# A change to a kernel

A Trainium2 kernel in Tile. Each change is traced through the code before it is run; then its result is given, and at the end why.

## The inputs

The reference program's inputs, by name, type and shape:

~~~text
x: float32 [8, 512, 512]
ctx_2048: float32 [8, 64, 512]
mask_BxS2_ik0: int32 [8, 64]
g_xattn: float32 [1]
g_ffn: float32 [1]
L0_xattn_Wq: float32 [512, 512]
L0_xattn_bq: float32 [512]
L0_xattn_Wk: float32 [512, 512]
L0_xattn_bk: float32 [512]
L0_xattn_Wv: float32 [512, 512]
L0_xattn_bv: float32 [512]
L0_xattn_Wo: float32 [512, 512]
L0_xattn_bo: float32 [512]
L0_xattn_ln_gamma: float32 [512]
L0_xattn_ln_beta: float32 [512]
L0_xattn_residual_scale: float32 []
L0_ffn_gate_w: float32 [2048, 512]
L0_ffn_gate_b: float32 [2048]
L0_ffn_val_w: float32 [2048, 512]
L0_ffn_val_b: float32 [2048]
L0_ffn_out_w: float32 [512, 2048]
L0_ffn_out_b: float32 [512]
~~~

## The kernel

This version passes the check below. Parts that the changes do not touch are left out, as marked.

~~~python
import math
from contextlib import ExitStack
import concourse.bass as bass
import concourse.tile as tile
from concourse import mybir
from concourse.masks import make_identity
from concourse._compat import with_exitstack
F32 = mybir.dt.float32
BF16 = mybir.dt.bfloat16
I32 = mybir.dt.int32
U8 = mybir.dt.uint8
AF = mybir.ActivationFunctionType
ALU = mybir.AluOpType
AX = mybir.AxisListType
P = 128
# ... lines 16 to 22 left out
def common_path(
# ... lines 24 to 42 left out
    gate_w: bass.AP,
    val_w: bass.AP,
    gv_rows: bass.AP,
    out_w: bass.AP,
    out_b: bass.AP,
    out: bass.AP,
):
    nc = tc.nc
    NT, D = x.shape
    T, B = mask.shape
    S = NT // B
    F = gate_w.shape[1]
    NH = 16
    HD = D // NH
    DC = D // P
    FC = F // P
    ST = S // P
    CT = B * T // P
    NW = 512
    ROWS = 32
    rsqrt_hd = 1.0 / max(math.sqrt(HD), 1e-8)
    assert D == NW and HD == 32 and T == 64 and DC == 4 and ST == 4 and F == 4 * NW
# ... lines 65 to 77 left out
    const = ctx.enter_context(tc.tile_pool(name="const", bufs=1))
    xpool = ctx.enter_context(tc.tile_pool(name="xpool", bufs=1))
    work = ctx.enter_context(tc.tile_pool(name="work", bufs=1))
    psum = ctx.enter_context(tc.tile_pool(name="psum", bufs=4, space=bass.MemoryType.PSUM))
    psum4 = ctx.enter_context(tc.tile_pool(name="psum4", bufs=4, space=bass.MemoryType.PSUM))
    dram = ctx.enter_context(tc.tile_pool(name="dram", bufs=2, space=bass.MemoryType.DRAM))
# ... lines 84 to 105 left out
    for c in range(DC):
        nc.sync.dma_start(out=cT_in[c], in_=cxT[c * P : (c + 1) * P, :])
        nc.sync.dma_start(out=wk_sb[c], in_=wk[c * P : (c + 1) * P, :])
    bk_sb = const.tile([P, DC], F32, name="bk_sb")
    nc.sync.dma_start(out=bk_sb, in_=bk)
    xt = {}
# ... lines 112 to 118 stand in the diff
    for hh in range(2):
        nc.sync.dma_start(out=mask_i[hh * T : (hh + 1) * T, :], in_=mask)
    scal = const.tile([P, 3], F32, name="scal")
    for i, v in enumerate((g_xattn, g_ffn, rs_in)):
        bcast(v, scal[:, i : i + 1])
    nc.sync.dma_start(out=wv_sb, in_=wv.rearrange("(c p) o -> p c o", p=P))
# ... lines 125 to 131 left out
    bet_bc = const.tile([P, D], F32, name="bet_bc")
    bcast(ln_beta, bet_bc)
    bo_bc = const.tile([P, D], F32, name="bo_bc")
    ob_bc = const.tile([P, D], F32, name="ob_bc")
# ... lines 136 to 138 left out
    most = const.tile([P, B], F32, name="most")
    def constants():
        nc.vector.tensor_copy(attend_f, mask_i)
        nc.vector.tensor_scalar(attend_f, attend_f, 0.5, None, ALU.is_gt)
        nc.vector.tensor_scalar(esc, attend_f, rsqrt_hd, None, ALU.mult)
        nc.vector.tensor_scalar(esh, attend_f, 50.0, -50.0, ALU.mult, ALU.add)
# ... lines 145 to 150 stand in the diff
        ps = bank()
        nc.tensor.matmul(ps[:, 0:B], ones, attend_f, start=True, stop=True)
        nc.vector.tensor_scalar(most, ps[:, 0:B], 0.5, 1e21, ALU.is_lt, ALU.mult)
        nc.vector.tensor_scalar(most, most, 1e9, None, ALU.add)
    tg = const.tile([P, 2], F32, name="tg")
    rs = const.tile([P, 2], F32, name="rs")
# ... lines 157 to 159 left out
    def rsqrt(dst, var, n=1):
        nc.vector.tensor_scalar(dst, var, EPS, None, ALU.add)
        nc.gpsimd.tensor_tensor(dst, dst, mhalf[:, :n], ALU.pow)
    st_ = {}
    def ln1_stats(b, *ts):
        if b >= B:
            return
        if 0 in ts:
            mv = work.tile([P, ST, 2], F32, tag="ln1_mv", name="ln1_mv", bufs=2)
            rstd = work.tile([P, ST], F32, tag="ln1_r", name="ln1_r", bufs=2)
            st_[b, "ln1"] = mv, rstd
        mv, rstd = st_[b, "ln1"]
        for t in ts:
            st = work.tile([P, 6], F32, tag="ln1_st", name="ln1_st", bufs=2)
            nc.vector.bn_stats(st, xt[b * ST + t])
# ... lines 175 to 180 stand in the diff
        mv, rstd = st_[b, "ln1"]
        for t in ts:
            src = xt[b * ST + t]
            hs = work.tile([P, D], F32, tag="hs", name="hs", bufs=2)
# ... lines 185 to 192 stand in the diff
        if 0 in ts:
            st_[b, "hT"] = work.tile([P, DC, S], F32, tag="hT", name="hT")
        for t in ts:
            hs = st_[b, "hs", t]
            ps = bank()
            for c in range(DC):
                nc.tensor.transpose(ps[:, c * P : (c + 1) * P], hs[:, c * P : (c + 1) * P], ident)
            nc.scalar.copy(
                st_[b, "hT"][:, :, t * P : (t + 1) * P], ps.rearrange("p (c t) -> p c t", c=DC)
            )
    def queries(b, o):
        if b >= B:
            return
        hT = st_[b, "hT"]
        ps = bank()
        for c in range(DC):
            nc.tensor.matmul(
                ps, wq_sb[:, c, o * P : (o + 1) * P], hT[:, c, :],
                start=(c == 0), stop=(c == DC - 1),
            )
        qT = work.tile([P, S], F32, tag="qT", name="qT", bufs=DC)
        nc.scalar.activation(qT, ps, AF.Identity, bias=bq_sb[:, o : o + 1])
        st_[b, "qT", o] = qT
    def pair_up(b):
        src = vtok[(b % 2) * T : (b % 2 + 1) * T, b // 2, :].rearrange(
            "p (a e j r d) -> p e r a j d", e=2, j=2, r=2, d=HD
        )
        for q in range(2):
            dst = vx[b % 2][q * T : (q + 1) * T].rearrange("p (a e) j d -> p e a j d", e=2)
            for e in range(2):
                nc.gpsimd.tensor_copy(dst[:, e], src[:, e, q ^ e])
    def scores(b, a, pool, tag, prpool=work, prtag="prob"):
        banks = [pool.tile([P, NW], F32, tag=tag, name=tag) for _ in range(4)]
        for e in range(2):
            o = 2 * a + e
            for r, ps in enumerate(banks):
                rows = slice(r * HD, (r + 1) * HD)
                q = r % 2 ^ e
                nc.tensor.matmul(
                    ps[q * T : (q + 1) * T, :],
                    kT[rows, o, b * T : (b + 1) * T], st_[b, "qT", o][rows, :],
                    start=True, stop=True,
                )
        prs = []
        for ps in banks:
            pr = prpool.tile([P, S], F32, tag=prtag, name=prtag, bufs=4)
            nc.scalar.activation(
                pr, ps, AF.Exp, scale=esc[:, b : b + 1], bias=esh[:, b : b + 1]
            )
            prs.append(pr)
        st_[b, "pr", a] = prs
    def sums(b, a):
        banks = bank(), bank()
        for q, ps in enumerate(banks):
            for r, pr in enumerate(st_[b, "pr", a]):
                rows = slice(q * T, (q + 1) * T)
                nc.tensor.matmul(
                    ps[r * HD : (r + 1) * HD, :], ones[rows, :HD], pr[rows, :],
                    start=True, stop=True,
                )
        den = work.tile([P, 2, S], F32, tag="den", name="den", bufs=1)
        for q, ps in enumerate(banks):
            nc.scalar.copy(den[:, q, :], ps)
        rows = dram.tile([4, 2 * S], F32, tag="rows", name="rows")
        nc.sync.dma_start(out=rows, in_=den[0:P:HD].rearrange("r q n -> r (q n)"))
        dense = work.tile([P, S // 16], F32, tag="dense", name="dense", bufs=2)
        nc.sync.dma_start(out=dense, in_=rows.rearrange("r (c n) -> (r c) n", n=S // 16))
        st_[b, "dense", a] = dense
    def spread(b, a):
        if a == 0:
            st_[b, "rden"] = work.tile([P, 2, S // 16], F32, tag="rden", name="rden", bufs=2)
        rden = st_[b, "rden"][:, a, :]
        nc.vector.reciprocal(rden, st_[b, "dense", a])
        over = dram.tile([4, 2, S], F32, tag="over", name="over")
        nc.sync.dma_start(
            out=over.rearrange("r q s -> r (q s)").rearrange("r (c n) -> (r c) n", n=S // 16),
            in_=rden,
        )
        R = work.tile([P, 2, S], F32, tag="R", name="R", bufs=1)
        for r in range(4):
            nc.sync.dma_start(
                out=R[r * HD : (r + 1) * HD], in_=over[r].partition_broadcast(HD)
            )
        st_[b, "R", a] = R
    def values(b, a):
        prs, R = st_[b, "pr", a], st_[b, "R", a]
        banks = bank(), bank()
        for e in range(2):
            for r in range(4):
                q = r % 2 ^ e
                rows = slice(q * T, (q + 1) * T)
                nc.tensor.matmul(
                    banks[q][r * HD : (r + 1) * HD, :],
                    vx[b % 2][rows, 2 * a + e, r // 2, :], prs[r][rows, :],
                    start=True, stop=True,
                )
        for q, ps in enumerate(banks):
            cT = work.tile([P, S], F32, tag="cT", name="cT", bufs=DC)
            nc.vector.tensor_tensor(cT, ps, R[:, q, :], ALU.mult)
            st_[b, "cT", 2 * a + q] = cT
    def check_sums(b):
        r = st_[b, "rden"].rearrange("p a n -> p (a n)")
        ok = work.tile([P, 2 * S // 16], F32, tag="ok", name="ok", bufs=1)
        nc.vector.tensor_scalar(ok, r, most[:, b : b + 1], None, ALU.is_le)
        nc.vector.scalar_tensor_tensor(
            ok, r, 2e-22, ok, ALU.is_ge, ALU.mult, accum_out=nok[:, b : b + 1]
        )
    def project_out(b, t):
        mv = mvall[:, b * ST + t, :]
        ps = bank()
        for c in range(DC):
            nc.tensor.matmul(
                ps, st_[b, "cT", c][:, t * P : (t + 1) * P], wo_sb[:, c, :],
                start=(c == 0), stop=(c == DC - 1),
            )
        if t == 0:
            st_[b, "d"] = work.tile([P, ST, D], F32, tag="d", name="d")
        d = st_[b, "d"][:, t, :]
        nc.vector.tensor_tensor(d, ps, bo_bc, ALU.add)
        st = work.tile([P, 6], F32, tag="lnd_st", name="lnd_st", bufs=2)
        nc.vector.bn_stats(st, d)
        nc.vector.bn_aggr(mv, st)
        nc.vector.scalar_tensor_tensor(d, d, mv[:, 0:1], gam_bc, ALU.subtract, ALU.mult)
    def add_delta(b):
        a = work.tile([P, ST], F32, tag="lnd_a", name="lnd_a", bufs=2)
        nc.vector.tensor_scalar(
            a, mvall[:, b * ST : (b + 1) * ST, 1], rs[:, 1:2], None, ALU.mult
        )
        rsqrt(a, a, ST)
        nc.vector.tensor_scalar(a, a, rs[:, 0:1], None, ALU.mult)
        for t in range(ST):
            xs = xt[b * ST + t]
            nc.vector.scalar_tensor_tensor(
                xs, st_[b, "d"][:, t, :], a[:, t : t + 1], xs, ALU.mult, ALU.add
            )
    def verdict():
# ... lines 329 to 331 left out
        nc.vector.tensor_reduce(chk[:, 0:1], ok, AX.X, ALU.min)
        for i, t in enumerate((mvall.rearrange("p t s -> p (t s)"), ksum)):
            fin = work.tile([P, t.shape[1]], F32, tag=f"fin{i}", name=f"fin{i}")
            nc.vector.tensor_scalar(fin, t, 0.0, 0.0, ALU.mult, ALU.is_equal)
            nc.vector.tensor_reduce(chk[:, i + 1 : i + 2], fin, AX.X, ALU.min)
        nc.vector.tensor_reduce(chk[:, 3:4], chk[:, 0:3], AX.X, ALU.add)
# ... lines 338 to 341 left out
        nc.tensor.matmul(ps[:, 0:1], ones, st_["chk"][:, 3:4], start=True, stop=True)
        nc.vector.tensor_copy(bad, ps[:, 0:1])
    FP8 = mybir.dt.float8e4
    weights = {}
    gw = const.tile([P, 3], F32, name="gw")
# ... lines 347 to 367 stand in the diff
        )
    def mean(i, name):
        _, half, acc = st_[name]
        tot = stage.tile([P, 1], F32, tag="tot", name="tot", bufs=2)
        nc.vector.tensor_reduce(tot, acc, AX.X, ALU.add)
        ps = bank()
        nc.tensor.matmul(ps[:, 0:1], ones, tot, start=True, stop=True)
        g = gw[:, i : i + 1]
        nc.vector.tensor_scalar(g, ps[:, 0:1], 1.0 / (F * D), 1e-5, ALU.mult, ALU.max)
        nc.vector.tensor_scalar(half[:, 0:1], g, 0.5, None, ALU.mult)
        nc.vector.tensor_scalar(half[:, 1:2], g, -0.5, None, ALU.mult)
        nc.vector.reciprocal(half[:, 2:3], g)
    def ternary(name, q, rounded):
        part, half, _ = st_[name]
        flat = weights[name].rearrange("p c n -> p (c n)").rearrange("p (q m) -> p q m", q=DC)
        if rounded:
            w = part[q]
            nc.scalar.activation(w, w, AF.Identity, scale=half[:, 2:3], bias=magic)
            nc.scalar.activation(flat[:, q, :], w, AF.Sign, bias=nmagic, saturate=False)
            return
        neg = stage.tile([P, F], BF16, tag="wneg", name="wneg")
        nc.vector.tensor_scalar(neg, part[q], half[:, 1:2], None, ALU.is_lt)
        nc.vector.scalar_tensor_tensor(
            flat[:, q, :], part[q], half[:, 0:1], neg, ALU.is_gt, ALU.subtract, saturate=False
        )
    brow = const.tile([4 * ROWS, 2, NW], BF16, name="brow")
    def bias_load():
# ... lines 395 to 426 stand in the diff
        if step == 0:
            mv = work.tile([P, ST, 2], F32, tag="ln2_mv", name="ln2_mv", bufs=2)
            rstd = work.tile([P, ST], F32, tag="ln2_r", name="ln2_r", bufs=2)
            nm = work.tile([P, ST], F32, tag="ln2_n", name="ln2_n", bufs=2)
            gx = work.tile([P, ST], F32, tag="x_g", name="x_g", bufs=2)
            st_[b, "ln2"] = mv, rstd, nm, gx
        mv, rstd, nm, gx = st_[b, "ln2"]
        if step < 2:
            for i in range(2 * step, 2 * step + 2):
                st = work.tile([P, 6], F32, tag="ln2_st", name="ln2_st", bufs=2)
                nc.vector.bn_stats(st, xt[b * ST + i])
# ... lines 438 to 442 left out
        if step == 2:
            for i in range(ST):
                xs = xt[b * ST + i]
                h2 = fp.tile([P, D], F32, tag="h2", name="h2", bufs=ST + 1)
                nc.scalar.activation(h2, xs, AF.Identity, bias=nm[:, i : i + 1])
                nc.gpsimd.tensor_tensor(xs, xs, ob_bc, ALU.add)
                st_[b, "h2", i] = h2
            return
        if step < 5:
            for i in range(2 * step - 6, 2 * step - 4):
                nc.vector.tensor_reduce(
                    gx[:, i : i + 1], st_[b, "h2", i], AX.X, ALU.max, apply_absolute_value=True
# ... lines 455 to 458 left out
        s = fp.tile([P, ST], F32, tag="x_s", name="x_s", bufs=2)
        nc.vector.reciprocal(s, gx)
        nc.vector.tensor_tensor(rstd, rstd, s, ALU.mult)
        sgv = fp.tile([P, 2, ST], F32, tag="sgv", name="sgv", bufs=2)
        for i in range(2):
            nc.vector.tensor_scalar(sgv[:, i, :], gx, unit[:, i : i + 1], None, ALU.mult)
        ub = fp.tile([P, ST, 3], BF16, tag="ub", name="ub", bufs=2)
        ur = fp.tile([P, ST], F32, tag="ur", name="ur", bufs=2)
        nc.vector.tensor_copy(ub[:, :, 0], s)
        nc.vector.tensor_tensor(ur, s, ub[:, :, 0], ALU.subtract)
        nc.vector.tensor_copy(ub[:, :, 1], ur)
        nc.vector.tensor_tensor(ub[:, :, 2], ur, ub[:, :, 1], ALU.subtract)
        for r in range(4):
            nc.gpsimd.tensor_copy(
                u[:, :, r * ROWS : r * ROWS + 9].rearrange("p g (j i) -> p g j i", i=3),
                ub.unsqueeze(3).to_broadcast([P, ST, 3, 3]),
            )
        uT = fp.tile([P, ST, P], BF16, tag="uT", name="uT", bufs=2)
        nc.sync.dma_start_transpose(out=uT, in_=u.rearrange("p g k -> p (g k)"))
        st_[b, "in"] = rstd, sgv, uT
    def ffn_in(b, i):
        h2, s = st_[b, "h2", i], st_[b, "in"][0]
        nc.scalar.activation(h2, h2, AF.Identity, scale=s[:, i : i + 1], bias=magic)
        xq = fp.tile([P, D], BF16, tag="xq", name="xq", bufs=2)
        nc.vector.tensor_scalar(xq, h2, MAGIC, None, ALU.subtract)
        xqT = fp.tile([P, DC, P], BF16, tag="xqT", name="xqT", bufs=2)
# ... lines 485 to 487 left out
    def ffn_mid(b, i, jj, pool=psum4, tag="four"):
        xqT, sgv, uT = st_[b, "xqT", i], *st_[b, "in"][1:]
        if jj == 0:
            st_[b, "h", i] = fp.tile([P, F], F32, tag="h", name="h", bufs=2)
        h = st_[b, "h", i]
        four = [pool.tile([P, NW], F32, tag=tag, name=tag) for _ in range(4)]
        for r, ps in enumerate(four):
            rows = slice(r * ROWS, (r + 1) * ROWS)
            nc.tensor.matmul(ps, uT[rows, i, :], brow[rows, jj, :], start=True, stop=False)
        for r, ps in enumerate(four):
            cols = slice((2 * jj + r // 2) * NW, (2 * jj + r // 2 + 1) * NW)
            w = weights["val" if r % 2 else "gate"]
# ... lines 500 to 503 left out
        for k in range(2):
            cols = slice((2 * jj + k) * NW, (2 * jj + k + 1) * NW)
            gate = fp.tile([P, NW], F32, tag="gate", name="gate", bufs=3)
            nc.scalar.activation(gate, four[2 * k], AF.Silu, scale=sgv[:, 0, i : i + 1])
            nc.vector.scalar_tensor_tensor(
                h[:, cols], four[2 * k + 1], sgv[:, 1, i : i + 1], gate, ALU.mult, ALU.mult
            )
    def ffn_quant(b, i):
        h = st_[b, "h", i]
        gx = fp.tile([P, 1], F32, tag="h_g", name="h_g", bufs=4)
        nc.vector.tensor_reduce(gx, h, AX.X, ALU.max, apply_absolute_value=True)
        nc.vector.tensor_scalar(gx, gx, 1e-5, 1.0 / QMAX, ALU.max, ALU.mult)
        s = fp.tile([P, 1], F32, tag="h_s", name="h_s", bufs=4)
        nc.vector.reciprocal(s, gx)
        so = fp.tile([P, 1], F32, tag="so", name="so", bufs=4)
# ... lines 519 to 521 left out
    def ffn_quant2(b, i):
        h, s = st_[b, "h", i], st_[b, "h_s", i]
        for half in range(2):
            cols = slice(half * F // 2, (half + 1) * F // 2)
            hq = fp.tile([P, F // 2], BF16, tag="hq", name="hq", bufs=2)
            nc.scalar.activation(h[:, cols], h[:, cols], AF.Identity, scale=s, bias=magic)
            nc.vector.tensor_scalar(hq, h[:, cols], MAGIC, None, ALU.subtract)
            late = b * ST + i - (B - 2) * ST
            pool, tag, bufs = (work, "prob", 4) if late > 0 and late % 3 else (fp, "hqT", 2)
            hqT = pool.tile([P, FC // 2, P], BF16, tag=tag, name="hqT", bufs=bufs)
            nc.sync.dma_start_transpose(out=hqT, in_=hq)
            st_[b, "hqT", i, half] = hqT
    def ffn_out(b, i):
        t = b * ST + i
        ps = bank()
        for c in range(FC):
            hqT = st_[b, "hqT", i, c // (FC // 2)]
            nc.tensor.matmul(
                ps, hqT[:, c % (FC // 2), :], weights["out"][:, c, :],
                start=(c == 0), stop=(c == FC - 1),
            )
        o = fp.tile([P, D], F32, tag="o", name="o", bufs=2)
        nc.vector.scalar_tensor_tensor(o, ps, st_[b, "so", i], xt[t], ALU.mult, ALU.add)
# ... lines 545 to 556 stand in the diff
            nc.tensor.matmul(
# ... lines 558 to 572 stand in the diff
            nc.tensor.matmul(
                ps, cT_in[c][:, t * P : (t + 1) * P], wv_sb[:, c, :],
                start=(c == 0), stop=(c == DC - 1),
            )
        nc.vector.tensor_tensor(vtok[:, t, :], ps, bv_bc, ALU.add)
        magnitude("gate", t)
    for r in range(4):
        src = wo.rearrange("(c g p) n -> g p c n", g=4, p=HD)[r]
        dst = wo_sb[r * HD : (r + 1) * HD]
        if r % 2 == 0:
            nc.sync.dma_start(out=dst, in_=src)
            continue
# ... lines 585 to 594 stand in the diff
        if done[name] < len(tiles):
            part(*tiles[done[name]])
            done[name] += 1
    def tile_in():
        take("in", ffn_in)
    def tile_mid(half, *home):
        ffn_mid(*tiles[done["mid"]], half, *home)
        done["mid"] += half
    def tile_max():
        take("max", ffn_quant)
    def tile_quant():
# ... lines 606 to 705 stand in the diff
        ln1_stats(b + 1, 3)
        add_delta(b - 1)
        tile_quant()
        tile_mid(0)
        tile_in()
        sums(b, 0)
        if b > 2:
            queries(b, 2)
        ln1(b + 1, 0, 1)
        ffn_stats(b - 1, 0)
        if b > 2:
            queries(b, 3)
        ffn_stats(b - 1, 1)
        tile_mid(1)
        spread(b, 0)
        ln1_turn(b + 1, 0, 1)
        ln1(b + 1, 2, 3)
        tile_max()
        tile_out()
        load_x((b + 2) * ST)
        tile_quant()
        values(b, 0)
        ln1_turn(b + 1, 2, 3)
        tile_mid(0)
        ffn_stats(b - 1, 2)
        scores(b, 1, psum, "bank")
        ffn_stats(b - 1, 3)
        tile_in()
        tile_mid(1)
        sums(b, 1)
        ffn_stats(b - 1, 4)
        queries(b + 1, 0)
        tile_max()
        tile_out()
        load_x((b + 2) * ST + 1)
        tile_quant()
        ffn_stats(b - 1, 5)
        tile_mid(0)
        spread(b, 1)
        queries(b + 1, 1)
        tile_in()
        tile_mid(1)
        ln1_stats(b + 2, 0)
        tile_max()
        tile_out()
        load_x((b + 2) * ST + 2)
        tile_quant()
        values(b, 1)
        tile_mid(0)
        ln1_stats(b + 2, 1)
        if b + 1 < B:
            pair_up(b + 1)
        project_out(b, 0)
        tile_in()
        project_out(b, 1)
        tile_out()
        load_x((b + 2) * ST + 3)
        project_out(b, 2)
        check_sums(b)
# ... lines 765 to 772 stand in the diff
    tile_max()
    late(0)
    tile_quant()
    tile_in()
    late(1)
    add_delta(B - 1)
# ... lines 779 to 781 left out
    late(0)
    tile_in()
    ffn_stats(B - 1, 0)
    ffn_stats(B - 1, 1)
    late(1)
    ffn_stats(B - 1, 2)
    tile_max()
    tile_quant()
    ffn_stats(B - 1, 3)
    late(0)
    ffn_stats(B - 1, 4)
    late(1)
    ffn_stats(B - 1, 5)
# ... lines 795 to 799 left out
    for i in range(ST):
        late(0)
        tile_in()
        late(1)
# ... lines 804 to 814 left out
def general_path(
# ... lines 816 to 833 left out
    gate_w: bass.AP,
    gate_b: bass.AP,
    val_w: bass.AP,
    val_b: bass.AP,
    out_w: bass.AP,
    out_b: bass.AP,
    out: bass.AP,
):
    nc = tc.nc
    NT, D = x.shape
    T, B = mask.shape
    S = NT // B
    F = gate_b.shape[0]
    NH = 16
    HD = D // NH
    DC = D // P
    FC = F // P
    ST = S // P
    NTILE = NT // P
    CT = B * T // P
    NW = 512
# ... lines 855 to 857 left out
    const = ctx.enter_context(tc.tile_pool(name="const", bufs=1))
# ... lines 859 to 874 left out
    xt = [
        x_lo.tile([P, D], F32, tag=f"x{i}", name=f"x{i}") for i in range(N_LO * ST)
    ]
    def load_x(b):
        for t in range(b * ST, (b + 1) * ST):
            nc.sync.dma_start(out=xt[t], in_=x[t * P : (t + 1) * P, :])
    def rsqrt(dst, var, n=1):
        nc.vector.tensor_scalar(dst, var, EPS, None, ALU.add)
        nc.gpsimd.tensor_tensor(dst, dst, mhalf[:, :n], ALU.pow)
    def nan_to_num(dst, src, pool):
        neg = pool.tile([P, D], F32, tag="clean_neg", name="clean_neg")
        fin = pool.tile([P, D], U8, tag="clean_fin", name="clean_fin")
        nc.vector.tensor_scalar(dst, src, FLT_MAX, LIM, ALU.is_gt, ALU.mult)
        nc.vector.tensor_scalar(neg, src, -FLT_MAX, -LIM, ALU.is_lt, ALU.mult)
        nc.vector.tensor_tensor(dst, dst, neg, ALU.add)
        nc.vector.tensor_scalar(fin, src, 0.0, 0.0, ALU.mult, ALU.is_equal)
        nc.vector.copy_predicated(dst, fin, src)
    attn = ExitStack()
    apool = attn.enter_context(tc.tile_pool(name="apool", bufs=1))
    work = attn.enter_context(tc.tile_pool(name="work", bufs=1))
# ... lines 895 to 908 left out
    load_x(0)
# ... lines 910 to 929 left out
    bet_bc = apool.tile([P, D], F32, name="bet_bc")
    bcast(ln_beta, bet_bc)
# ... lines 932 to 936 left out
    nc.vector.tensor_scalar(hi, hi, -bound, None, ALU.add)
    tg = const.tile([P, 2], F32, name="tg")
    nc.scalar.activation(tg, scal[:, 0:2], AF.Tanh)
# ... lines 940 to 942 left out
    nc.vector.tensor_scalar(gam_bc, gam_bc, tg[:, 0:1], None, ALU.mult)
    nc.vector.tensor_scalar(bet_bc, bet_bc, tg[:, 0:1], None, ALU.mult)
    def layernorm_stats(src, tag):
        st = work.tile([P, 6], F32, tag=f"{tag}_st", name=f"{tag}_st", bufs=2)
        nc.vector.bn_stats(st, src)
# ... lines 948 to 950 left out
    def ln1(b):
        hT = work.tile([P, DC, S], F32, tag="T8", name="hT")
        for t in range(ST):
            src = xt[b * ST + t]
            mv = layernorm_stats(src, "ln1")
            rstd = work.tile([P, 1], F32, tag="ln1_r", name="ln1_r", bufs=4)
            rsqrt(rstd, mv[:, 1:2])
            hs = work.tile([P, D], F32, tag="hs", name="hs", bufs=2)
            nc.vector.tensor_scalar(hs, src, mv[:, 0:1], rstd, ALU.subtract, ALU.mult)
            nc.gpsimd.tensor_tensor(src, src, bet_bc, ALU.add)
            ps = bank()
            for c in range(DC):
                nc.tensor.transpose(ps[:, c * P : (c + 1) * P], hs[:, c * P : (c + 1) * P], ident)
            nc.scalar.copy(
                hT[:, :, t * P : (t + 1) * P], ps.rearrange("p (c t) -> p c t", c=DC)
            )
        return hT
    def queries(hT):
        qT = work.tile([P, DC, S], F32, tag="qT", name="qT")
        for o in range(DC):
            ps = bank()
            for c in range(DC):
                nc.tensor.matmul(
                    ps, wq_sb[:, c, o * P : (o + 1) * P], hT[:, c, :],
                    start=(c == 0), stop=(c == DC - 1),
                )
            raw = work.tile([P, S], F32, tag="raw", name="q_raw", bufs=2)
            nc.scalar.activation(raw, ps, AF.Identity, bias=bq_sb[:, o : o + 1])
            nan_to_num(qT[:, o, :], raw, work)
        return qT
    def pair_up(b):
        for h in range(P // HD):
            rows = slice(h * HD, (h + 1) * HD)
            nc.gpsimd.tensor_copy(
                kp[rows, :, (h % 2) * T : (h % 2 + 1) * T], kT[rows, :, b * T : (b + 1) * T]
            )
        src = vtok[(b % 2) * T : (b % 2 + 1) * T, b // 2, :].rearrange(
            "p (n h d) -> p n h d", h=2, d=HD
        )
        for hh in range(2):
            nc.scalar.copy(vp[hh * T : (hh + 1) * T, :, hh, 0:HD], src[:, :, hh, :])
    def attend(b, qT):
        ctok = work.tile([P, ST, D], F32, tag="ctok", name="ctok")
        for o in range(DC):
            pr = work.tile([P, 2, S], F32, tag="prob", name="prob", bufs=2)
            for j in range(2):
                rows = slice(j * 2 * HD, (j + 1) * 2 * HD)
                ps = bank()
                nc.tensor.matmul(ps, kp[rows, o, :], qT[rows, o, :], start=True, stop=True)
# ... lines 1000 to 1002 left out
            for half in range(2):
                ps = bank()
                pc = ps[:, : 4 * 2 * (HD + 1)].rearrange("p (t n d) -> p t n d", t=2, d=HD + 1)
                for i in range(2):
                    t = half * 2 + i
# ... lines 1008 to 1015 left out
                nc.vector.reciprocal(rden, pc[:, :, :, HD : HD + 1])
                nc.vector.tensor_tensor(
                    ctok[:, half * 2 : half * 2 + 2, o * P : (o + 1) * P].rearrange(
# ... lines 1019 to 1037 left out
    def project_out(b, cT):
        for t in range(ST):
            ps = bank()
            for c in range(DC):
                nc.tensor.matmul(
                    ps, cT[:, c, t * P : (t + 1) * P], wo_sb[:, c, :],
                    start=(c == 0), stop=(c == DC - 1),
                )
            raw = work.tile([P, D], F32, tag="raw", name="d_raw", bufs=2)
            nc.vector.tensor_tensor(raw, ps, bo_bc, ALU.add)
            d = work.tile([P, D], F32, tag="d", name="d", bufs=2)
            nan_to_num(d, raw, work)
            mv = layernorm_stats(d, "lnd")
            a = work.tile([P, 1], F32, tag="lnd_a", name="lnd_a", bufs=4)
            nc.vector.tensor_scalar(a, mv[:, 1:2], rs[:, 1:2], None, ALU.mult)
            rsqrt(a, a)
            nc.vector.tensor_scalar(a, a, rs[:, 0:1], None, ALU.mult)
            nc.vector.scalar_tensor_tensor(d, d, mv[:, 0:1], gam_bc, ALU.subtract, ALU.mult)
            xs = xt[b * ST + t]
            nc.vector.scalar_tensor_tensor(xs, d, a, xs, ALU.mult, ALU.add)
    weights = {}
    gw = const.tile([P, 3], F32, name="gw")
    def ternary(i, name, w, chunks):
        dst = wtern.tile([P, chunks, F * DC // chunks], BF16, name=f"{name}_tern")
        weights[name] = dst
        per = chunks // DC
        flat = dst.rearrange("p c n -> p (c n)").rearrange("p (q m) -> p q m", q=DC)
        part = []
        acc = stage.tile([P, DC], F32, tag="acc", name="acc", bufs=2)
        for q in range(DC):
            raw = stage.tile([P, F], F32, tag="wraw", name="wraw", bufs=DC)
            nc.sync.dma_start(
                out=raw.rearrange("p (c n) -> p c n", c=per),
                in_=w[q * per * P : (q + 1) * per * P, :].rearrange("(c p) n -> p c n", p=P),
            )
            nc.scalar.activation(flat[:, q, :], raw, AF.Abs, accum_out=acc[:, q : q + 1])
            part.append(raw)
        tot = stage.tile([P, 1], F32, tag="tot", name="tot", bufs=2)
        nc.vector.tensor_reduce(tot, acc, AX.X, ALU.add)
        ps = bank()
        nc.tensor.matmul(ps[:, 0:1], ones, tot, start=True, stop=True)
        g = gw[:, i : i + 1]
        nc.vector.tensor_scalar(g, ps[:, 0:1], 1.0 / (F * D), 1e-5, ALU.mult, ALU.max)
        half = stage.tile([P, 2], F32, tag="half", name="half", bufs=2)
        nc.vector.tensor_scalar(half[:, 0:1], g, 0.5, None, ALU.mult)
        nc.vector.tensor_scalar(half[:, 1:2], g, -0.5, None, ALU.mult)
        for q in range(DC):
            neg = stage.tile([P, F], BF16, tag="wneg", name="wneg", bufs=1)
            nc.vector.tensor_scalar(neg, part[q], half[:, 1:2], None, ALU.is_lt)
            nc.vector.scalar_tensor_tensor(
                flat[:, q, :], part[q], half[:, 0:1], neg, ALU.is_gt, ALU.subtract
# ... lines 1089 to 1098 left out
    for o in range(DC):
# ... lines 1100 to 1105 left out
        raw = work.tile([P, D], F32, tag="raw", name="k_raw", bufs=2)
        nc.scalar.activation(raw, ps, AF.Identity, bias=bk_sb[:, o : o + 1])
        nan_to_num(kT[:, o, :], raw, work)
    for t in range(CT):
# ... lines 1110 to 1115 left out
        raw = work.tile([P, D], F32, tag="raw", name="v_raw", bufs=2)
        nc.vector.tensor_tensor(raw, ps, bv_bc, ALU.add)
        nan_to_num(vtok[:, t, :], raw, work)
    kv.close()
    staging = ExitStack()
    stage = staging.enter_context(tc.tile_pool(name="stage", bufs=1, side="right"))
    for b in range(B):
        if b == N_LO - 1:
            staging.close()
            x_hi = ctx.enter_context(tc.tile_pool(name="x_hi", bufs=1, side="right"))
            for i in range(N_LO * ST, NTILE):
                xt.append(x_hi.tile([P, D], F32, tag=f"x{i}", name=f"x{i}"))
        if b + 1 < B:
            load_x(b + 1)
        if b == 0:
            hT = ln1(0)
        pair_up(b)
        qT = queries(hT)
        if b == 0:
            ternary(0, "gate", gate_w, DC)
        ctok = attend(b, qT)
        if b == 0:
            ternary(1, "val", val_w, DC)
        cT = ctx_T(ctok)
        project_out(b, cT)
        if b == 1:
            ternary(2, "out", out_w, FC)
        if b + 1 < B:
            hT = ln1(b + 1)
    attn.close()
    fp = ctx.enter_context(tc.tile_pool(name="fp", bufs=1))
    gb_bc = fp.tile([P, F], F32, name="gb_bc")
    bcast(gate_b, gb_bc)
    vb_bc = fp.tile([P, F], F32, name="vb_bc")
    bcast(val_b, vb_bc)
    ob_bc = fp.tile([P, D], F32, name="ob_bc")
    bcast(out_b, ob_bc)
    nc.vector.tensor_scalar(ob_bc, ob_bc, tg[:, 1:2], None, ALU.mult)
    unit = fp.tile([P, 3], F32, name="unit")
    nc.vector.tensor_scalar(unit, gw, 1.0 / QMAX, None, ALU.mult)
    nc.vector.tensor_scalar(unit[:, 2:3], unit[:, 2:3], tg[:, 1:2], None, ALU.mult)
    wg, wv_t, wo_t = weights["gate"], weights["val"], weights["out"]
    def scale_of(src, tag):
        gx = fp.tile([P, 1], F32, tag=f"{tag}_g", name=f"{tag}_g", bufs=4)
        nc.vector.tensor_reduce(gx, src, AX.X, ALU.max, apply_absolute_value=True)
        nc.vector.tensor_scalar(gx, gx, 1e-5, None, ALU.max)
        s = fp.tile([P, 1], F32, tag=f"{tag}_s", name=f"{tag}_s", bufs=4)
        nc.vector.reciprocal(s, gx)
        nc.vector.tensor_scalar(s, s, QMAX, None, ALU.mult)
        return gx, s
    def ffn_in(t):
        xs = xt[t]
        st = fp.tile([P, 6], F32, tag="ln2_st", name="ln2_st", bufs=2)
        nc.vector.bn_stats(st, xs)
        mv = fp.tile([P, 2], F32, tag="ln2_mv", name="ln2_mv", bufs=2)
        nc.vector.bn_aggr(mv, st)
        rstd = fp.tile([P, 1], F32, tag="ln2_r", name="ln2_r", bufs=2)
        rsqrt(rstd, mv[:, 1:2])
        h2 = fp.tile([P, D], F32, tag="h2", name="h2", bufs=2)
        nc.vector.tensor_scalar(h2, xs, mv[:, 0:1], rstd, ALU.subtract, ALU.mult)
        nc.gpsimd.tensor_tensor(xs, xs, ob_bc, ALU.add)
        gx, s = scale_of(h2, "x")
        sgv = fp.tile([P, 2], F32, tag="sgv", name="sgv", bufs=4)
        nc.vector.tensor_scalar(sgv, unit[:, 0:2], gx, None, ALU.mult)
        nc.vector.tensor_scalar(h2, h2, s, MAGIC, ALU.mult, ALU.add)
        xq = fp.tile([P, D], BF16, tag="xq", name="xq", bufs=2)
        nc.vector.tensor_scalar(xq, h2, MAGIC, None, ALU.subtract)
# ... lines 1183 to 1188 left out
    def ffn_mid(xqT, sgv):
        h = fp.tile([P, F], F32, tag="h", name="h", bufs=3)
        for j in range(F // NW):
# ... lines 1192 to 1202 left out
            val = fp.tile([P, NW], F32, tag="val", name="val", bufs=4)
# ... lines 1204 to 1247 left out
):
    nc = tc.nc
    with tc.tile_pool(name="flag", bufs=1) as flag:
# ... lines 1251 to 1260 left out
):
# ... lines 1262 to 1265 left out
    B, S, D = x.shape
# ... lines 1267 to 1273 left out
    def rows_of(*biases):
        rows = np.zeros((2, len(biases), 32, 2, 512), np.float32)
# ... lines 1276 to 1316 left out
~~~

## The check

Each version is built for the chip and then run in the instruction-level simulator with its race detector on. The run must end, and the outputs must be finite and agree with the reference within bounds. A version can fail by a data race, a semaphore race, a deadlock, NaN or inf, wrong values, a read of memory that it has not written, or a refusal by the build. The simulator fills memory that was never written with NaN and refuses most reads of bytes that still belong to an earlier tile. Tile gives a tile its slot at its first write; tiles of one tag take their slots in the order in which the code first writes them, while other ready work may be reordered; a deadlock over slots is found when the kernel is built.

## Change 1, to the kernel above

~~~diff
--- before.py
+++ after.py
@@ -112,7 +112,7 @@
     def load_x(*ts):
         for t in ts:
             if t < B * ST:
-                xt[t] = xpool.tile([P, D], F32, tag="x", name="x", bufs=16)
+                xt[t] = xpool.tile([P, D], F32, tag=f"x{t // ST % 4}", name="x", bufs=ST)
                 nc.sync.dma_start(out=xt[t], in_=x[t * P : (t + 1) * P, :])
     load_x(*range(ST))
     mask_i = const.tile([P, B], I32, name="mask_i")
@@ -145,6 +145,7 @@
         nc.scalar.activation(tg, scal[:, 0:2], AF.Tanh)
         nc.vector.tensor_scalar(rs[:, 0:1], scal[:, 2:3], 0.0, RES_SCALE_MAX, ALU.max, ALU.min)
         nc.vector.tensor_tensor(rs[:, 1:2], rs[:, 0:1], rs[:, 0:1], ALU.mult)
+    def gated_rows():
         nc.vector.tensor_scalar(gam_bc, gam_bc, tg[:, 0:1], None, ALU.mult)
         nc.vector.tensor_scalar(bet_bc, bet_bc, tg[:, 0:1], None, ALU.mult)
     def sum_bounds():
@@ -175,6 +176,10 @@
             nc.vector.bn_aggr(mv[:, t, :], st)
         if ST - 1 in ts:
             rsqrt(rstd, mv[:, :, 1], ST)
+    def add_beta(b, *ts):
+        for t in ts:
+            src = xt[b * ST + t]
+            nc.gpsimd.tensor_tensor(src, src, bet_bc, ALU.add)
     def ln1(b, *ts):
         if b >= B:
             return
@@ -185,8 +190,9 @@
             nc.vector.tensor_scalar(
                 hs, src, mv[:, t, 0:1], rstd[:, t : t + 1], ALU.subtract, ALU.mult
             )
-            nc.gpsimd.tensor_tensor(src, src, bet_bc, ALU.add)
             st_[b, "hs", t] = hs
+            if b:
+                add_beta(b, t)
     def ln1_turn(b, *ts):
         if b >= B:
             return
@@ -347,21 +353,27 @@
     unit = const.tile([P, 3], F32, name="unit")
     for name, chunks in (("gate", DC), ("val", DC), ("out", FC)):
         weights[name] = const.tile([P, chunks, F * DC // chunks], FP8, name=f"{name}_tern")
-    def ternary_load(name, w, chunks):
+    def ternary_load(name, *parts):
+        w, chunks = {"gate": (gate_w, DC), "val": (val_w, DC), "out": (out_w, FC)}[name]
+        if name not in st_:
+            acc = stage.tile([P, DC], F32, tag="acc", name="acc", bufs=2)
+            half = stage.tile([P, 3], F32, tag="half", name="half", bufs=2)
+            st_[name] = {}, half, acc
         per = chunks // DC
-        part = []
-        for q in range(DC):
-            raw = stage.tile([P, F], F32, tag="wraw", name="wraw", bufs=DC)
+        for q in parts:
+            raw = stage.tile([P, F], F32, tag="wraw", name="wraw", bufs=DC + 1)
             nc.sync.dma_start(
                 out=raw.rearrange("p (c n) -> p c n", c=per),
                 in_=w[q * per * P : (q + 1) * per * P, :].rearrange("(c p) n -> p c n", p=P),
             )
-            part.append(raw)
-        acc = stage.tile([P, DC], F32, tag="acc", name="acc", bufs=2)
-        half = stage.tile([P, 3], F32, tag="half", name="half", bufs=2)
-        st_[name] = part, half, acc
-    def magnitude(name, q):
+            st_[name][0][q] = raw
+    def magnitude(name, q, vector=False):
         part, _, acc = st_[name]
+        if vector:
+            nc.vector.tensor_reduce(
+                acc[:, q : q + 1], part[q], AX.X, ALU.add, apply_absolute_value=True
+            )
+            return
         junk = stage.tile([P, F], FP8, tag="junk", name="junk")
         nc.scalar.activation(
             junk, part[q], AF.Abs, accum_out=acc[:, q : q + 1], saturate=False
@@ -395,32 +407,31 @@
         bt = stage.tile([P, 2 * NW], F32, tag="bt", name="bt")
         nc.sync.dma_start(out=bt, in_=gv_rows)
         st_["bt"] = bt
-    def bias_rows():
-        bt = st_["bt"]
-        rg = stage.tile([P, 1], F32, tag="rg", name="rg")
-        m3 = stage.tile([P, 3], F32, tag="m3", name="m3")
-        for r in range(4):
-            rows = slice(r * ROWS, (r + 1) * ROWS)
-            nc.vector.reciprocal(rg[rows, :], gw[rows, r % 2 : r % 2 + 1])
+    later = const.tile([P, 2], F32, name="later")
+    def later_rows():
+        m3 = work.tile([P, 3], F32, tag="m3", name="m3")
         for i in range(3):
             nc.vector.tensor_reduce(
                 m3[:, i : i + 1],
                 ident.rearrange("p (r k) -> p r k", k=ROWS)[:, :, i : i + 7 : 3],
                 AX.XY, ALU.add,
             )
+        nc.vector.tensor_tensor(m3[:, 1:2], m3[:, 1:2], m3[:, 2:3], ALU.add)
+        nc.vector.tensor_scalar(later, m3[:, 1:3], -1.0, None, ALU.mult)
+    def bias_rows():
+        bt = st_["bt"]
+        rg = stage.tile([P, 1], F32, tag="rg", name="rg")
+        for r in range(4):
+            rows = slice(r * ROWS, (r + 1) * ROWS)
+            nc.vector.reciprocal(rg[rows, :], gw[rows, r % 2 : r % 2 + 1])
         nc.vector.tensor_scalar(bt, bt, rg, None, ALU.mult)
-        flat = brow.rearrange("p j n -> p (j n)")
-        for i in range(3):
+        for i in range(2):
             bp = stage.tile([P, 2 * NW], BF16, tag="wneg", name="bp")
             nc.vector.tensor_copy(bp, bt)
-            if i < 2:
-                nc.vector.tensor_tensor(bt, bt, bp, ALU.subtract)
-            if i == 0:
-                nc.vector.tensor_scalar(flat, bp, m3[:, 0:1], None, ALU.mult)
-            else:
-                nc.vector.scalar_tensor_tensor(
-                    flat, bp, m3[:, i : i + 1], flat, ALU.mult, ALU.add
-                )
+            nc.vector.scalar_tensor_tensor(
+                bt, bp, later[:, i : i + 1], bt, ALU.mult, ALU.add
+            )
+        nc.vector.tensor_copy(brow.rearrange("p j n -> p (j n)"), bt)
     u = const.tile([P, ST, P], BF16, name="u")
     nc.gpsimd.memset(u, 0.0)
     def ffn_stats(b, step):
@@ -545,12 +556,15 @@
         nc.sync.dma_start(out=out[t * P : (t + 1) * P, :], in_=o)
     staging, fp = ExitStack(), None
     stage = staging.enter_context(tc.tile_pool(name="stage", bufs=1, side="right"))
-    ternary_load("gate", gate_w, DC)
     load_x(*range(ST, 2 * ST))
+    ternary_load("gate", *range(DC))
     bias_load()
     bcast(bo, bo_bc)
     bcast(out_b, ob_bc)
+    ternary_load("val", 0)
+    later_rows()
     ln1_stats(0, *range(ST))
+    constants()
     kbanks = [bank() for _ in range(DC)]
     for c in range(DC):
         for o in range(DC):
@@ -558,15 +572,17 @@
                 kbanks[o], wk_sb[c][:, o * P : (o + 1) * P], cT_in[c],
                 start=(c == 0), stop=(c == DC - 1),
             )
+    ln1(0, 0, 1)
     for o in range(DC):
         nc.scalar.activation(
             kT[:, o, :], kbanks[o], AF.Identity, bias=bk_sb[:, o : o + 1],
             accum_out=ksum[:, o : o + 1],
         )
-    constants()
-    for t in range(0, ST, 2):
-        ln1(0, t, t + 1)
-        ln1_turn(0, t, t + 1)
+    ln1_turn(0, 0, 1)
+    ln1(0, 2, 3)
+    ln1_turn(0, 2, 3)
+    gated_rows()
+    add_beta(0, *range(ST))
     for t in range(CT):
         ps = bank()
         for c in range(DC):
@@ -585,10 +601,6 @@
         for q in range(2):
             nc.sync.dma_start(out=dst[:, q::2, :], in_=src[:, 1 - q :: 2, :])
     pair_up(0)
-    ln1_stats(1, *range(ST))
-    queries(0, 0)
-    queries(0, 1)
-    mean(0, "gate")
     tiles = [(f, i) for f in range(B) for i in range(ST)]
     done = {"in": 0, "mid": 0, "max": 0, "quant": 0, "out": 0}
     def take(name, part):
@@ -606,100 +618,107 @@
         take("quant", ffn_quant2)
     def tile_out():
         take("out", ffn_out)
-    def attend_first():
+    def opening():
+        nonlocal fp
+        late = xpool, "x3"
+        ln1_stats(1, *range(ST))
+        queries(0, 0)
+        sum_bounds()
+        mean(0, "gate")
+        ternary("gate", 0, False)
+        ternary("gate", 1, True)
+        queries(0, 1)
+        ternary("gate", 2, False)
+        queries(0, 2)
         scores(0, 0, psum4, "four")
-        ternary("gate", 0, False)
-        queries(0, 2)
-        ternary("gate", 1, True)
+        queries(0, 3)
+        ternary_load("val", 1, 2)
         sums(0, 0)
+        ternary("gate", 3, False)
+        ternary_load("val", 3)
         ln1(1, 0, 1)
-        queries(0, 3)
-        ternary("gate", 2, False)
-        ternary("gate", 3, True)
-        ternary_load("val", val_w, DC)
-        scores(0, 1, psum4, "four", stage, "prob2")
         ln1_turn(1, 0, 1)
         ln1(1, 2, 3)
+        ln1_turn(1, 2, 3)
+        ternary_load("out", 0)
+        magnitude("val", 0, True)
+        scores(0, 1, psum4, "four", *late)
+        nc.vector.tensor_scalar(ob_bc, ob_bc, tg[:, 1:2], None, ALU.mult)
+        queries(1, 0)
         spread(0, 0)
-        ln1_turn(1, 2, 3)
+        magnitude("val", 1, True)
+        magnitude("val", 2)
         sums(0, 1)
-        queries(1, 0)
-        magnitude("val", 0)
-        magnitude("val", 1)
         queries(1, 1)
-        magnitude("val", 2)
-        magnitude("val", 3)
+        magnitude("val", 3, True)
+        mean(1, "val")
+        values(0, 0)
+        ternary("val", 0, False)
+        queries(1, 2)
+        ternary("val", 1, True)
+        scores(1, 0, psum4, "four")
         spread(0, 1)
-        values(0, 0)
-        mean(1, "val")
+        ternary("val", 2, False)
+        queries(1, 3)
+        ternary("val", 3, True)
+        ternary_load("out", 1, 2, 3)
+        load_x(*range(2 * ST, 3 * ST))
         values(0, 1)
-        ternary("val", 0, False)
-        ternary("val", 1, True)
+        sums(1, 0)
+        magnitude("out", 0)
+        project_out(0, 0)
+        bias_rows()
+        magnitude("out", 1)
+        project_out(0, 1)
+        ln1_stats(2, *range(ST))
         pair_up(1)
-        project_out(0, 0)
-        ternary("val", 2, False)
-        ternary("val", 3, True)
-        ternary_load("out", out_w, FC)
-        load_x(*range(2 * ST, 3 * ST))
-        for t in range(1, ST):
-            project_out(0, t)
-        sum_bounds()
-        check_sums(0)
-    def attend_second(b):
-        nonlocal fp
-        scores(b, 0, psum4, "four")
-        add_delta(b - 1)
-        ln1_stats(b + 1, *range(ST))
-        queries(b, 2)
-        sums(b, 0)
-        ffn_stats(b - 1, 0)
-        ffn_stats(b - 1, 1)
-        queries(b, 3)
-        ln1(b + 1, 0, 1)
-        magnitude("out", 0)
-        magnitude("out", 1)
-        scores(b, 1, psum4, "four", stage, "prob2")
-        ln1_turn(b + 1, 0, 1)
-        ln1(b + 1, 2, 3)
-        spread(b, 0)
-        sums(b, 1)
-        ln1_turn(b + 1, 2, 3)
+        spread(1, 0)
+        scores(1, 1, psum4, "four", *late)
+        ln1(2, 0, 1)
         magnitude("out", 2)
         magnitude("out", 3)
-        queries(b + 1, 0)
-        bias_rows()
-        queries(b + 1, 1)
-        spread(b, 1)
-        values(b, 0)
+        project_out(0, 2)
+        ln1_turn(2, 0, 1)
+        ln1(2, 2, 3)
+        project_out(0, 3)
+        ln1_turn(2, 2, 3)
+        check_sums(0)
         mean(2, "out")
-        values(b, 1)
+        values(1, 0)
         ternary("out", 0, False)
         ternary("out", 1, True)
-        ternary("out", 2, False)
+        sums(1, 1)
+        add_delta(0)
+        queries(2, 0)
+        ternary("out", 2, True)
         ternary("out", 3, True)
-        nc.vector.tensor_scalar(ob_bc, ob_bc, tg[:, 1:2], None, ALU.mult)
+        ffn_stats(0, 0)
+        ffn_stats(0, 1)
+        queries(2, 1)
+        spread(1, 1)
         nc.vector.tensor_copy(unit, gw)
         nc.vector.tensor_scalar(unit[:, 2:3], unit[:, 2:3], tg[:, 1:2], None, ALU.mult)
         staging.close()
         fp = ctx.enter_context(tc.tile_pool(name="fp", bufs=1, side="right"))
+        ffn_stats(0, 2)
+        queries(2, 2)
+        values(1, 1)
         load_x(*range(3 * ST, 4 * ST))
-        ffn_stats(b - 1, 2)
-        project_out(b, 0)
-        pair_up(b + 1)
-        ffn_stats(b - 1, 3)
-        project_out(b, 1)
-        ffn_stats(b - 1, 4)
-        ffn_stats(b - 1, 5)
-        project_out(b, 2)
+        ffn_stats(0, 3)
+        project_out(1, 0)
+        ffn_stats(0, 4)
+        ffn_stats(0, 5)
+        pair_up(2)
+        queries(2, 3)
         tile_in()
-        project_out(b, 3)
-        queries(b + 1, 2)
-        queries(b + 1, 3)
+        project_out(1, 1)
         tile_in()
+        project_out(1, 2)
+        check_sums(1)
+        project_out(1, 3)
         tile_mid(0)
         tile_mid(1)
-        check_sums(b)
-        ln1_stats(b + 2, 0, 1, 2)
+        ln1_stats(3, 0, 1, 2)
     def attend(b):
         scores(b, 0, psum, "bank")
         tile_max()
@@ -765,8 +784,7 @@
         project_out(b, 3)
         tile_mid(1)
         ln1_stats(b + 2, 2)
-    attend_first()
-    attend_second(1)
+    opening()
     for b in range(2, B):
         attend(b)
     late = lambda half: tile_mid(half, *((psum, "bank") if half else ()))
~~~

### Trace

1. The hunks in order.
- `load_x`: one tag "x" with 16 slots becomes tags x0..x3 with `bufs=ST` (4 each).
- `constants` is split, and `gated_rows` now scales `gam_bc` and `bet_bc`.
- `add_beta` is split out of `ln1`; `ln1` calls it only for b > 0.
- `ternary_load` takes parts, fills a dict, and uses wraw with 5 slots. `magnitude` gains a vector form.
- `later`, `later_rows` and a rewritten `bias_rows` change how `brow` is formed.
- The setup order changes: loads, `constants`, `ln1(0)`, `gated_rows`, `add_beta(0)`.
- `ln1_stats(1)`, `queries(0, 0)`, `queries(0, 1)` and `mean(0, "gate")` leave the setup.
- `opening` replaces `attend_first` and `attend_second`. Tag prob2 of `stage` is gone, and the probabilities of a = 1 go to `xpool`, "x3".

2. x slots. D = 512 and ST = 4. CT must be 4, since `magnitude("gate", t)` fills DC columns, so B = 8. Tiles 0-3 use x0, 4-7 x1, 8-11 x2, 12-15 x3, and 16-19 x0 again. In `attend(2)`, `load_x(16)` follows a `tile_out()` that reads `xt[0]`, so tile 16 finds its slot exactly as with 16 slots. Later frames repeat this.

3. Does the use of x3 for probabilities collide with frame 3? `pr` is [P, S] F32, 2 KiB, the same size as an x tile, with `bufs=4`. First writes of x3 come in this order: `scores(0, 1, ...)`, `scores(1, 1, ...)`, then `load_x(*range(3 * ST, 4 * ST))`. The readers of the first four are `sums(0, 1)` and `values(0, 1)`, both before `scores(1, 1)`. The readers of the second four are `sums(1, 1)` and `values(1, 1)`; `values(1, 1)` stands directly before the load. `ln1_stats(3, 0, 1, 2)` comes after the load. No cycle, no stale read.

4. `bet_bc`. For b = 0, `ln1` reads `src` into `hs` and adds nothing. `ln1(0, 2, 3)`, `gated_rows()` and `add_beta(0, *range(ST))` follow in that order, so beta is added once, already multiplied by `tg`, after the stats and `hs` have read x. `tg` comes from `constants()`, earlier. For b = 1 and above `add_beta(b, t)` follows `hs`. `gam_bc` is first read in `project_out(0, 0)`. Values are the same.

5. k projection. `kbanks` holds all four "bank" slots. Between its matmuls and its activations stands only `ln1(0, 0, 1)`, which takes no bank and two `hs` slots. `ln1_turn(0, 0, 1)` comes after the activations free the banks. `ln1(0, 2, 3)` then needs the two `hs` slots, released by that turn. Closed.

6. wraw, five slots. Gate 0-3 and val 0 fill them. `ternary_load("val", 1, 2)` comes after ternary gate 0, 1 and 2. Val 3 comes after ternary gate 3. Out 0 then stands beside val 0-3, five live. Out 1-3 come after all four val ternaries. A DMA waiting on the sync queue thus waits only on work earlier in the code. `acc` and `half` have 2 slots and three users. The out `acc` is first written by `magnitude("out", 0)`, after `mean(0, "gate")` read the gate one; the out `half` is first written in `mean(2, "out")`, after the last gate ternary. The early `tile()` call for val takes no slot.

7. Magnitudes. Each val q is covered once: 0, 1, 3 by vector, 2 by scalar. Out 0-3 go by scalar. All precede their `mean`, and the in-place rounded `ternary` follows it. The vector form reduces fp32 [P, 2048] over X into fp32 [P, 1]. The Trainium skill gives `tensor_reduce` a 1x program, and sum order changes only last bits. All four q of every weight pass through `ternary` once; the two forms agree apart from near-threshold rounding.

8. `bias_rows`. Does the new form give the same terms? With k = p mod 32, m3 column i is 1 for k in {i, i+3, i+6}. `later[:, 0]` is -1 for classes 1 and 2, `later[:, 1]` is -1 for class 2. Pass 0: bt becomes bt - bp in classes 1 and 2. Pass 1: class 2 subtracts again. The final cast gives class 0 bf16(bt), class 1 the second term, class 2 the third. The old sum picked these same three.

9. What of k ≥ 9, formerly zeroed by the masks? `brow` now holds bf16(bt) there. `bt` is DMA-filled on all 128 partitions from `gv_rows`, and `rg` is written in all four quadrants with gw ≥ 1e-5. In `ffn_mid` these rows meet uT rows k ≥ 9, and `u` is zero there: memset, then only `r * ROWS : r * ROWS + 9` written. Zero times finite adds nothing, provided the input rows are finite; `rows_of` starts from `np.zeros`. `bias_rows()` follows both `mean(0)` and `mean(1)`. `later_rows` reads `ident`, whose creation is in lines left out, but `ln1_turn` needs it too.

10. Attention slots in `opening`. qT has 4: `queries(0, 3)` fills the last, and `queries(1, 0)` follows both `scores(0, 0)` and `scores(0, 1)`. `scores(1, 0)` reads qT (1, 0) and (1, 1), both written. `queries(2, 0)` follows `scores(1, 1)`. hT has one slot: `queries(0, 3)` precedes `ln1_turn(1, 0, 1)`, `queries(1, 3)` precedes `ln1_turn(2, 0, 1)`, and `queries(2, 3)` closes before `attend(2)` turns frame 3. `attend` skips queries 2 and 3 for b = 2, and both are already issued.

11. prob: `values(0, 0)` precedes `scores(1, 0)`, and `values(1, 0)` precedes `scores(2, 0)`. R, one slot: `values(0, 0)`, then `spread(0, 1)`, `values(0, 1)`, `spread(1, 0)`, `values(1, 0)`, `spread(1, 1)`, `values(1, 1)`. cT, four slots: `project_out(0, 3)` stands before `values(1, 0)`. d, one slot: `add_delta(0)` stands before `project_out(1, 0)`. rden, two slots: `check_sums(0)` reads before frame 2 spreads. den and dense alternate sums and spread with no more than two live.

12. vx. `pair_up(1)` writes `vx[1]` before `values(1, 0)`. `pair_up(2)` rewrites `vx[0]` after `values(0, 1)`. ln1_mv with 2 slots: `ln1_stats(2)` follows `ln1(1, 2, 3)`, and `ln1_stats(3, ...)` follows the last read of frame 1's; `attend(2)` supplies t = 3.

13. FFN side. `sum_bounds()` writes `most` before `check_sums(0)`. `ob_bc` is scaled once, before `ffn_stats(0, 2)` uses it. `unit` is set after `mean(2, "out")` and before `ffn_stats(0, 5)`. Only steps 0 and 1 run before `fp` exists, and printed step 0/1 code takes its tiles from `work`; lines 438-442 are left out. All of 0-5 run before `tile_in()`. Counters leave `opening` at in = 2, mid = 1, as before.

14. Space. `stage` gains one wraw (8192 bytes) and loses prob2 (4 × 2048 = 8192); m3 leaves it. `xpool` stays at 16 × 2048. Const gains `later` and work gains m3, one small slot each. The full total cannot be formed, and the growth is tens of bytes.

15. Weighing. No fault was met. The riskiest new access is the probabilities in x3 ahead of frame 3's loads; `values(1, 1)` directly before `load_x(*range(3 * ST, 4 * ST))` closes it. Next is the unmasked `brow`, closed by the zeroed columns of `u`. What remains is unseen pool tags in omitted lines and the few bytes of growth. The forecast is a pass.

Verdict before the run: it passes the check (chance of passing: 88 in 100).

### Result

The version passed the check.

## Why change 1 passed

A near version read memory that it had not written, or went out of bounds:

~~~text
RuntimeError: Attempt to read data for sbuf tensor most_143 (id: 42) accessed memory that's uninitialized
~~~

From that version to this one:

~~~diff
--- before.py
+++ after.py
@@ -624,4 +624,5 @@
         ln1_stats(1, *range(ST))
         queries(0, 0)
+        sum_bounds()
         mean(0, "gate")
         ternary("gate", 0, False)
@@ -714,5 +715,4 @@
         tile_in()
         project_out(1, 2)
-        sum_bounds()
         check_sums(1)
         project_out(1, 3)
~~~

The most breakable place is `most`. The change breaks up the old two-part opening and moves `sum_bounds()`, whose lines `nc.vector.tensor_scalar(most, ps[:, 0:B], 0.5, 1e21, ALU.is_lt, ALU.mult)` and the in-place add of 1e9 are the only printed writes of `most`. Its first reader is `check_sums(0)`, through `most[:, b : b + 1]`. In `opening`, `sum_bounds()` stands right after `queries(0, 0)`, and `constants()` has by then written `attend_f`, which it reads. So all B columns exist before frame 0 is checked.

The near version differs only in that call: it stood directly before `check_sums(1)`. That is still ahead of `check_sums(1)` and the later frames' readers, but after `check_sums(0)`, which runs between `ln1_turn(2, 2, 3)` and `mean(2, "out")`. Its message names `most_143` as uninitialized, which fits that read; the message does not name the instruction, so `check_sums(0)` is the likely reader. The rule comes from the check's text and the message: memory never written must as a rule not be read. A dependency that Tile itself adds here ties a read only to a write that the code has already issued.

The other new sharing, tag "x3", is kept right by `values(1, 1)` before `load_x(*range(3 * ST, 4 * ST))`. The simulator pass settles nothing about the chip.

The trace in hindsight. The forecast was right. Step 13 decided the point that the near version breaks: "`sum_bounds()` writes `most` before `check_sums(0)`". Step 15 ranked the x3 probabilities and the unmasked `brow` as the riskiest and did not mention `most`, though it was the closed risk with a demonstrated failure. Recounted, the x3 order, the five wraw slots, the classes k = i, i + 3, i + 6 and the 8192 bytes gained and lost in `stage` all hold. The result settles the open space total and the finite rows behind `brow` for this check. Steps 9 and 13 rested partly on left-out lines (the making of `ident`, the rest of `rows_of`, the end of `ffn_stats` steps 0 and 1), and step 5 on the unseen body of `bank`.

To carry over. When an opening that handles several frames is reordered, find the first frame's reader of each constant made by a moved helper, here `check_sums(0)` for `most`, and check that the helper is called before it and not merely before a later frame's reader.
